# A change to a kernel

A Trainium2 kernel in Tile. Each change is traced through the code before it is run; then its result is given, and at the end why.

## The inputs

The reference program's inputs, by name, type and shape:

~~~text
x: float32 [4, 512, 512]
ctx_1024: float32 [4, 512, 256]
g_xattn: float32 [4]
g_ffn: float32 [4]
L0_xattn_in_proj_w: float32 [512, 256]
L0_xattn_conv_w: float32 [512, 1, 4]
L0_xattn_conv_b: float32 [512]
L0_xattn_x_proj_w: float32 [48, 512]
L0_xattn_dt_proj_w: float32 [512, 16]
L0_xattn_dt_proj_b: float32 [512]
L0_xattn_A_log: float32 [512, 16]
L0_xattn_D: float32 [512]
L0_ffn_w_gate: float32 [512, 2048]
L0_ffn_w_up: float32 [512, 2048]
L0_ffn_w_down: float32 [2048, 512]
L1_xattn_Wq: float32 [128, 256]
L1_xattn_bq: float32 [128]
L1_xattn_Wk: float32 [128, 256]
L1_xattn_bk: float32 [128]
L1_ffn_gate_w: float32 [1408, 512]
L1_ffn_up_w: float32 [1408, 512]
L1_ffn_down_w: float32 [512, 1408]
L1_ffn_gate_s: float32 [1408]
L1_ffn_up_s: float32 [1408]
L1_ffn_down_s: float32 [512]
L2_xattn_in_proj_w: float32 [512, 256]
L2_xattn_conv_w: float32 [512, 4]
L2_xattn_conv_b: float32 [512]
L2_xattn_x_proj_w: float32 [48, 512]
L2_xattn_dt_proj_w: float32 [512, 16]
L2_xattn_dt_proj_b: float32 [512]
L2_xattn_A_log: float32 [512, 16]
L2_xattn_D: float32 [512]
L2_ffn_gate_w: float32 [512, 1536]
L2_ffn_up_w: float32 [512, 1536]
L2_ffn_down_w: float32 [1536, 512]
L2_ffn_gate_scale: float32 [1536]
L2_ffn_up_scale: float32 [1536]
L2_ffn_down_scale: float32 [512]
L3_xattn_Wq: float32 [512, 2048]
L3_xattn_Wk: float32 [256, 2048]
L3_xattn_Wv: float32 [256, 2048]
L3_xattn_Wo: float32 [2048, 512]
L3_xattn_gq: float32 [128]
L3_xattn_gk: float32 [128]
L3_ffn_w1: float32 [2048, 512]
L3_ffn_b1: float32 [2048]
L3_ffn_gamma: float32 [2048]
L3_ffn_beta: float32 [2048]
L3_ffn_w2: float32 [512, 2048]
L3_ffn_b2: float32 [512]
~~~

## The kernel

This version passes the check below.

~~~python
import math
from contextlib import ExitStack
import concourse.bass as bass
import concourse.tile as tile
from concourse import mybir
from concourse._compat import with_exitstack
from concourse.masks import make_identity
F32 = mybir.dt.float32
FR = mybir.dt.float32r
BF = mybir.dt.bfloat16
F8 = mybir.dt.float8e4
I32 = mybir.dt.int32
AF = mybir.ActivationFunctionType
ALU = mybir.AluOpType
AX = mybir.AxisListType
PSUM = bass.MemoryType.PSUM
DRAM = bass.MemoryType.DRAM
ADD, SUB, MUL = ALU.add, ALU.subtract, ALU.mult
B, S, D, CD = 4, 512, 512, 256
NT = S // 128
NST = 16
HEADS = 16
EPS = 1e-5
MAGIC = 1.5 * 2.0**23
LP_K = 0.0052326900274688853004
LP = [
    (1.0093577340282977199, 1.1060625023771559725),
    (-1.4247358406733458876, 2.7021038989313971821),
    (-2.3216866705878227242, 0.4324069044169433609),
    (-0.082251842358894131528, 3.2574691114714844395),
]
PAR_M = {"conv": 0, "cb": 16, "db": 20, "D": 24, "A": 28}
PAR_MW = 92
PAR_BQ, PAR_BK = 184, 185
PAR_G1, PAR_U1 = 186, 197
PAR_G2, PAR_U2 = 208, 220
PAR_GQ, PAR_GK = 232, 233
PAR_W = 234
@with_exitstack
def tile_flamingo(ctx: ExitStack, tc: tile.TileContext, I, out, phases=None):
    nc = tc.nc
    v, s, g, pe, sy = nc.vector, nc.scalar, nc.gpsimd, nc.tensor, nc.sync
    pool = lambda name, **k: ctx.enter_context(tc.tile_pool(name=name, **k))
    cp = pool("const", bufs=1)
    xp = pool("x", bufs=7)
    xtp = pool("xT", bufs=4)
    wp = pool("w", bufs=7)
    hp = pool("h", bufs=5)
    tp = pool("t", bufs=7)
    wrp = pool("wr", bufs=2)
    smp = pool("sm", bufs=6)
    dr = pool("dr", bufs=1, space=DRAM)
    mm_p = pool("mm", bufs=4, space=PSUM)
    acc_p = pool("acc", bufs=2, space=PSUM)
    mb_p = pool("mb", bufs=2, space=PSUM)
    uid = [0]
    def nm(base):
        uid[0] += 1
        return f"{base}_{uid[0]}"
    def T(p, shape, dt, tag):
        return p.tile(shape, dt, tag=tag, name=nm(tag))
    def mmps():
        return T(mm_p, [128, 512], F32, "mm")
    def accps():
        return T(acc_p, [128, 512], F32, "acc")
    def mbps():
        return T(mb_p, [128, 512], F32, "mb")
    def t2():
        return T(tp, [128, 512], F32, "t2")
    def small(n):
        return T(smp, [128, n], F32, "sm")
    def fg():
        return tc.high_priority(offset=1_000_000)
    ident = cp.tile([128, 128], F32, name="ident")
    make_identity(nc, ident)
    ident_b = cp.tile([128, 128], BF, name="ident_b")
    v.tensor_copy(ident_b, ident)
    mhalf = cp.tile([128, 4], F32, name="mhalf")
    g.memset(mhalf, -0.5)
    ones = cp.tile([128, 1], F32, name="ones")
    v.memset(ones, 1.0)
    par = cp.tile([128, PAR_W], F32, name="par")
    sy.dma_start(par, I["par"])
    lpb = cp.tile([128, 4], F32, name="lpb")
    for i in range(4):
        v.memset(lpb[:, i : i + 1], LP[i][0])
    gt = cp.tile([128, 8], F32, name="gt")
    sy.dma_start(gt[:, 0:4], I["g_xattn"].partition_broadcast(128))
    sy.dma_start(gt[:, 4:8], I["g_ffn"].partition_broadcast(128))
    tg = cp.tile([128, 8], F32, name="tg")
    s.activation(tg, gt, AF.Tanh)
    tgh = cp.tile([128, 8], F32, name="tgh")
    v.tensor_scalar(tgh, tg, 0.5, None, op0=MUL)
    nA, cw, cb = [], [], []
    for l in range(2):
        o = l * PAR_MW
        a = cp.tile([128, 64], F32, name=f"nA{l}")
        s.activation(a, par[:, o + PAR_M["A"] : o + PAR_M["A"] + 64], AF.Exp)
        v.tensor_scalar(a, a, -1.0, None, op0=MUL)
        nA.append(a)
        c = cp.tile([128, 20], F32, name=f"cw{l}")
        v.tensor_scalar(c, par[:, o : o + 20], 0.5, None, op0=MUL)
        cw.append(c)
    hg1 = cp.tile([128, 11], F32, name="hg1")
    v.tensor_scalar(hg1, par[:, PAR_G1 : PAR_G1 + 11], 0.5, None, op0=MUL)
    gu1 = cp.tile([128, 11], F32, name="gu1")
    v.tensor_tensor(gu1, hg1, par[:, PAR_U1 : PAR_U1 + 11], op=MUL)
    hg2 = cp.tile([128, 12], F32, name="hg2")
    v.tensor_scalar(hg2, par[:, PAR_G2 : PAR_G2 + 12], 0.5, None, op0=MUL)
    gu2 = cp.tile([128, 12], F32, name="gu2")
    v.tensor_tensor(gu2, hg2, par[:, PAR_U2 : PAR_U2 + 12], op=MUL)
    gqk = cp.tile([128, 1], F32, name="gqk")
    v.scalar_tensor_tensor(
        gqk, par[:, PAR_GQ : PAR_GQ + 1], 1.0 / math.sqrt(128.0), par[:, PAR_GK : PAR_GK + 1], op0=MUL, op1=MUL
    )
    ds = []
    for i, (n, c) in enumerate((("L1_ds", 5), ("L2_ds", 6))):
        r = cp.tile([128, 512], F32, name=f"ds{i}")
        sy.dma_start(r, I[n].partition_broadcast(128))
        v.tensor_scalar(r, r, tg[:, c : c + 1], None, op0=MUL)
        ds.append(r)
    scr = {}
    def dram(key, shape, dt):
        t = dr.tile(shape, dt, name=nm("d" + key), tag=nm("d"))
        return t
    def split(dst, src, raw_in_psum=False, lo_eng=None):
        s.copy(dst[:, 0], src)
        (lo_eng or v).tensor_tensor(dst[:, 1], src, dst[:, 0], op=SUB)
    def unit(kind, i, cols=512):
        t = T(wp, [128, 2, cols], FR, "w")
        key = (kind, i)
        if key not in scr:
            raw = T(wrp, [128, 512], F32, "wr")
            sy.dma_start(raw[:, :cols], I[kind][i])
            split(t, raw[:, :cols], lo_eng=g)
            scr[key] = dram(kind, [128, 2 * cols], F32)
            sy.dma_start(scr[key], t.rearrange("p a c -> p (a c)").bitcast(F32))
        else:
            sy.dma_start(t.rearrange("p a c -> p (a c)").bitcast(F32), scr[key])
        return t
    def unit8(kind, pair):
        t = T(wp, [128, 2, 512], FR, "w")
        key = (kind, pair)
        if key not in scr:
            for j in range(2):
                raw = T(wrp, [128, 512], F32, "wr")
                sy.dma_start(raw, I[pair[j][0]][pair[j][1]])
                m = t2()
                v.tensor_scalar(m.bitcast(I32), raw.bitcast(I32), 0x7F800000, None, op0=ALU.bitwise_and)
                v.tensor_scalar(m, m, 2.0**-6, 1.5 * 2.0**20, op0=ALU.max, op1=MUL)
                v.tensor_tensor(raw, raw, m, op=ADD)
                v.tensor_tensor(t[:, j], raw, m, op=SUB)
            scr[key] = dram(kind, [128, 1024], F32)
            sy.dma_start(scr[key], t.rearrange("p a c -> p (a c)").bitcast(F32))
        else:
            sy.dma_start(t.rearrange("p a c -> p (a c)").bitcast(F32), scr[key])
        return t
    def unit_dtw(l):
        t = T(wp, [128, 2, 512], FR, "w")
        raw = T(wrp, [128, 512], F32, "wr")
        sy.dma_start(raw[:80], I[f"M{l}_dtw"])
        s.copy(t[:80, 0], raw[:80])
        v.tensor_tensor(t[32:48, 0], raw[32:48], t[32:48, 0], op=SUB)
        return t
    def rsqrt(a, n):
        g.tensor_tensor(a, a, mhalf[:, :n], op=ALU.pow)
    def mm3(ps, lh, ll, rh, rl, start, stop):
        pe.matmul(ps, lh, rh, start=start, stop=False)
        pe.matmul(ps, lh, rl, start=False, stop=False)
        pe.matmul(ps, ll, rh, start=False, stop=stop)
    xsc = [dr.tile([128, 512], F32, name=f"xsc{i}", tag=f"xsc{i}") for i in range(16)]
    def load_x(b, first=False):
        xs = []
        for t in range(NT):
            x = T(xp, [128, 512], F32, "x")
            sy.dma_start(x, I["x"][b * NT + t] if first else xsc[b * NT + t])
            xs.append(x)
        return xs
    def store_x(b, xs):
        for t in range(NT):
            sy.dma_start(xsc[b * NT + t], xs[t])
    def ln_stats(xs):
        n = len(xs)
        st = small(6 * n)
        mv = small(2 * n)
        for t in range(n):
            v.bn_stats(st[:, 6 * t : 6 * t + 6], xs[t])
            v.bn_aggr(mv[:, 2 * t : 2 * t + 2], st[:, 6 * t : 6 * t + 6])
        rs = small(2 * n)
        mv2 = mv.rearrange("p (t c) -> p t c", c=2)
        v.tensor_scalar(rs[:, :n], mv2[:, :, 1], EPS, None, op0=ADD)
        rsqrt(rs[:, :n], n)
        v.scalar_tensor_tensor(rs[:, n:], mv2[:, :, 0], -1.0, rs[:, :n], op0=MUL, op1=MUL)
        return rs, mv
    def ln(xs):
        rs, _ = ln_stats(xs)
        zs = []
        for t in range(len(xs)):
            z = t2()
            s.activation(z, xs[t], AF.Identity, scale=rs[:, t : t + 1], bias=rs[:, len(xs) + t : len(xs) + t + 1])
            zs.append(z)
        return zs
    def ln_T(xs):
        zs = ln(xs)
        r = []
        for k in range(4):
            ps = accps()
            for t in range(NT):
                pe.transpose(ps[:, t * 128 : t * 128 + 128], zs[t][:, k * 128 : k * 128 + 128], ident)
            u = T(xtp, [128, 2, 512], FR, "xT")
            split(u, ps)
            r.append(u)
        return r
    def down(b, xs, hs, ws, upd):
        for t in range(NT):
            ps = accps()
            n = len(hs)
            c = slice(t * 128, t * 128 + 128)
            for i in range(n):
                mm3(ps, hs[i][:, 0, c], hs[i][:, 1, c], ws[i][:, 0], ws[i][:, 1], i == 0, i == n - 1)
            upd(xs[t], ps)
    def upd_tg(col):
        def f(x, ps):
            v.scalar_tensor_tensor(x, ps, col, x, op0=MUL, op1=ADD)
        return f
    def upd_ds(rep):
        def f(x, ps):
            q = t2()
            v.tensor_tensor(q, ps, rep, op=MUL)
            g.tensor_tensor(x, x, q, op=ADD)
        return f
    ysc = {}
    def mamba_pre(l, b, mp):
        M = lambda tag, shape=(128, 512), dt=F32: T(mp, list(shape), dt, tag)
        po = l * PAR_MW
        cu = [unit("ctxT", 2 * b + k) for k in range(2)]
        iw = [unit(f"M{l}_in", k) for k in range(2)]
        xw = unit(f"M{l}_xp", 0, cols=320)
        us = []
        xd = mbps()
        for d in range(4):
            ps = mbps()
            c = slice(d * 128, d * 128 + 128)
            for k in range(2):
                mm3(ps, iw[k][:, 0, c], iw[k][:, 1, c], cu[k][:, 0], cu[k][:, 1], k == 0, k == 1)
            cv = M("mt")
            s.activation(cv, ps, AF.Identity, scale=cw[l][:, d * 4 + 3 : d * 4 + 4], bias=cw[l][:, 16 + d : 17 + d])
            for j in (1, 2, 3):
                v.scalar_tensor_tensor(
                    cv[:, j:], ps[:, : 512 - j], cw[l][:, d * 4 + 3 - j : d * 4 + 4 - j], cv[:, j:], op0=MUL, op1=ADD
                )
            th = M("mt")
            s.activation(th, cv, AF.Tanh)
            u = M("du")
            v.scalar_tensor_tensor(u, th, 1.0, cv, op0=ADD, op1=MUL)
            us.append(u)
            uu = M("mu", (128, 2, 512), FR)
            split(uu, u, lo_eng=g)
            c = slice(d * 80, d * 80 + 80)
            mm3(xd[:80], xw[:, 0, c], xw[:, 1, c], uu[:, 0], uu[:, 1], d == 0, d == 3)
        xf = M("mt")
        s.copy(xf[:80], xd[:80])
        st = M("st", dt=FR)
        s.copy(st[:80], xd[:80])
        v.tensor_tensor(st[64:80], xd[64:80], st[64:80], op=SUB)
        bcd = dram("bc", [32, 512], F32)
        sy.dma_start(bcd[0:16], xf[16:32])
        sy.dma_start(bcd[16:32], xf[48:64])
        dw = unit_dtw(l)
        dts, ys = [], []
        for d in range(4):
            ps = mbps()
            pe.matmul(ps, dw[:80, 0, d * 128 : d * 128 + 128], st[:80], start=True, stop=True)
            db = par[:, po + PAR_M["db"] + d : po + PAR_M["db"] + d + 1]
            t = M("mt")
            s.activation(t, ps, AF.Abs, bias=db)
            dt = M("dt")
            s.activation(dt, ps, AF.Relu, bias=db)
            s.activation(t, t, AF.Exp, scale=-1.0)
            ac = t
            for i in range(4):
                q = M("mt")
                s.activation(q, t, AF.Square, bias=lpb[:, i : i + 1])
                if i == 0:
                    ac = M("ma")
                    v.scalar_tensor_tensor(ac, q, LP[i][1], t, op0=ADD, op1=MUL)
                else:
                    v.scalar_tensor_tensor(ac, q, LP[i][1], ac, op0=ADD, op1=MUL)
            v.scalar_tensor_tensor(dt, ac, LP_K, dt, op0=MUL, op1=ADD)
            dts.append(dt)
            y = M("y")
            g.tensor_scalar(y, us[d], par[:, po + PAR_M["D"] + d : po + PAR_M["D"] + d + 1], 0.0, op0=MUL, op1=ADD)
            ys.append(y)
            v.tensor_tensor(us[d], dt, us[d], op=MUL)
        return l, b, bcd, us, dts, ys
    def mamba_scan(state, mp, red):
        l, b, bcd, us, dts, ys = state
        M = lambda tag, shape=(128, 512), dt=F32: T(mp, list(shape), dt, tag)
        for n in range(NST):
            bc = M("bc", (128, 2, 512))
            sy.dma_start(bc, bcd.rearrange("(c n) l -> n c l", c=2)[n].partition_broadcast(128))
            for d in range(4):
                ps = mbps()
                s.activation(ps, dts[d], AF.Exp, scale=nA[l][:, d * 16 + n : d * 16 + n + 1])
                db = M("db")
                g.tensor_tensor(db, us[d], bc[:, 0], op=MUL)
                v.tensor_tensor_scan(ps, ps, db, 0.0, MUL, ADD)
                v.tensor_tensor(db, ps, bc[:, 1], op=MUL)
                red(d).tensor_tensor(ys[d], ys[d], db, op=ADD)
        for d in range(4):
            ysc[l, b, d] = dram("y", [128, 512], F32)
            sy.dma_start(ysc[l, b, d], ys[d])
    def xmamba(l, b, xs):
        zs = ln(xs)
        for d in range(4):
            th = t2()
            s.activation(th, zs[d], AF.Tanh, scale=0.5)
            v.scalar_tensor_tensor(zs[d], th, 1.0, zs[d], op0=ADD, op1=MUL)
            y = t2()
            sy.dma_start(y, ysc[l, b, d])
            g.tensor_tensor(zs[d], zs[d], y, op=MUL)
        for t in range(NT):
            ps = accps()
            for d in range(4):
                pe.transpose(ps[:, d * 128 : d * 128 + 128], zs[d][:, t * 128 : t * 128 + 128], ident)
            col = tgh[:, 2 * l : 2 * l + 1]
            v.scalar_tensor_tensor(xs[t], ps, col, xs[t], op0=MUL, op1=ADD)
    def gate_up(xT, gh, uh, gl=None, ul=None):
        gp = mmps()
        up = mmps()
        for ps, wh, wl in ((gp, gh, gl), (up, uh, ul)):
            for k in range(4):
                c = slice(k * 128, k * 128 + 128)
                pe.matmul(ps, wh[:, c], xT[k][:, 0], start=k == 0, stop=False)
                pe.matmul(ps, wh[:, c], xT[k][:, 1], start=False, stop=wl is None and k == 3)
                if wl is not None:
                    pe.matmul(ps, wl[:, c], xT[k][:, 0], start=False, stop=k == 3)
        return gp, up
    def l0f(b, xs):
        xT = ln_T(xs)
        with tc.tile_pool(name=nm("r0"), bufs=4) as rp:
            for c in range(4):
                hf, ha = [], []
                for j in range(4):
                    wg = unit("L0_g", 4 * c + j)
                    wu = unit("L0_u", 4 * c + j)
                    gp, up = gate_up(xT, wg[:, 0], wu[:, 0], wg[:, 1], wu[:, 1])
                    h = rp.tile([128, 512], F32, tag="hf", name=nm("hf"), bufs=5)
                    s.activation(h, gp, AF.Tanh, scale=0.5)
                    v.scalar_tensor_tensor(h, h, 1.0, gp, op0=ADD, op1=MUL)
                    v.tensor_tensor(h, up, h, op=MUL)
                    a = rp.tile([128, 512], F32, tag="ha", name=nm("ha"), bufs=4)
                    s.activation(a, h, AF.Abs)
                    hf.append(h)
                    ha.append(a)
                cm = {}
                for i in range(4):
                    for j in range(i + 1, 4):
                        m = rp.tile([128, 512], BF, tag="cm", name=nm("cm"), bufs=8)
                        v.tensor_tensor(m, ha[i], ha[j], op=ALU.is_ge)
                        cm[i, j] = m
                hs = []
                for i, (p1, p2, o2, p3, o3, cmp, thr) in enumerate(
                    (
                        ((0, 1), (0, 2), ADD, (0, 3), ADD, ALU.is_ge, 2.0),
                        ((1, 2), (1, 3), ADD, (0, 1), SUB, ALU.is_ge, 1.0),
                        ((2, 3), (0, 2), SUB, (1, 2), SUB, ALU.is_ge, 0.0),
                        ((0, 3), (1, 3), ADD, (2, 3), ADD, ALU.is_le, 1.0),
                    )
                ):
                    m = rp.tile([128, 512], BF, tag="cm", name=nm("cm"), bufs=8)
                    v.tensor_tensor(m, cm[p1], cm[p2], op=o2)
                    v.tensor_tensor(m, m, cm[p3], op=o3)
                    v.scalar_tensor_tensor(hf[i], m, thr, hf[i], op0=cmp, op1=MUL)
                    u = T(hp, [128, 2, 512], FR, "h")
                    split(u, hf[i], lo_eng=g)
                    hs.append(u)
                ws = [unit("L0_d", 4 * c + j) for j in range(4)]
                down(b, xs, hs, ws, upd_tg(tgh[:, 4:5]))
    def act_mul(gp, up, hg, gu):
        h = t2()
        s.activation(h, gp, AF.Tanh, scale=hg)
        v.scalar_tensor_tensor(h, h, 1.0, gp, op0=ADD, op1=MUL)
        v.scalar_tensor_tensor(h, up, gu, h, op0=MUL, op1=MUL)
        u = T(hp, [128, 2, 512], FR, "h")
        split(u, h, lo_eng=g)
        return u
    def l1f(b, xs):
        xT = ln_T(xs)
        for blk in ((0, 1, 2, 3), (4, 5, 6, 7), (8, 9, 10)):
            hs = []
            for i in blk:
                wg = unit("L1_g", i)
                wu = unit("L1_u", i)
                gp, up = gate_up(xT, wg[:, 0], wu[:, 0], wg[:, 1], wu[:, 1])
                hs.append(act_mul(gp, up, hg1[:, i : i + 1], gu1[:, i : i + 1]))
            ws = [unit("L1_d", i) for i in blk]
            down(b, xs, hs, ws, upd_ds(ds[0]))
    def l2f(b, xs):
        xT = ln_T(xs)
        for blk in ((0, 1, 2, 3), (4, 5, 6, 7), (8, 9, 10, 11)):
            hs = []
            for i in blk:
                w = unit8("L2_gu", (("L2_g", i), ("L2_u", i)))
                gp, up = gate_up(xT, w[:, 0], w[:, 1])
                hs.append(act_mul(gp, up, hg2[:, i : i + 1], gu2[:, i : i + 1]))
            ws = [unit8("L2_d", (("L2_d", blk[2 * j]), ("L2_d", blk[2 * j + 1]))) for j in range(2)]
            for t in range(NT):
                ps = accps()
                c = slice(t * 128, t * 128 + 128)
                for i in range(4):
                    pe.matmul(ps, hs[i][:, 0, c], ws[i // 2][:, i % 2], start=i == 0, stop=False)
                    pe.matmul(ps, hs[i][:, 1, c], ws[i // 2][:, i % 2], start=False, stop=i == 3)
                upd_ds(ds[1])(xs[t], ps)
    def softmax_T(rp, q, k, emit, rq=None):
        pt = []
        for t in range(NT):
            ps = mmps()
            c = slice(t * 128, t * 128 + 128)
            mm3(ps, q[:, 0, c], q[:, 1, c], k[:, 0], k[:, 1], True, True)
            mx = small(4)
            v.tensor_reduce(mx[:, 0:1], ps, AX.X, ALU.max)
            r = rq[:, t : t + 1] if rq is not None else 1.0
            v.tensor_scalar(mx[:, 1:2], mx[:, 0:1], r, -1.0, op0=MUL, op1=MUL)
            p = rp.tile([128, 512], F32, tag="P", name=nm("P"), bufs=4)
            s.activation(p, ps, AF.Exp, scale=r, bias=mx[:, 1:2], accum_out=mx[:, 2:3])
            v.reciprocal(mx[:, 3:4], mx[:, 2:3])
            g.tensor_scalar(p, p, mx[:, 3:4], 0.0, op0=MUL, op1=ADD)
            pt.append(p)
        for kt in range(NT):
            ps = accps()
            for t in range(NT):
                pe.transpose(ps[:, t * 128 : t * 128 + 128], pt[t][:, kt * 128 : kt * 128 + 128], ident)
            u = rp.tile([128, 2, 512], FR, tag="pt", name=nm("pt"), bufs=2)
            split(u, ps)
            emit(kt, u)
    asc = {}
    def l1attn(b, rp):
        cu = [unit("ctxT", 2 * b + k) for k in range(2)]
        qk = []
        for j, (n, bc) in enumerate((("q", PAR_BQ), ("k", PAR_BK))):
            w = unit("L1_" + n, 0, cols=256)
            ps = mmps()
            for k in range(2):
                c = slice(k * 128, k * 128 + 128)
                mm3(ps, w[:, 0, c], w[:, 1, c], cu[k][:, 0], cu[k][:, 1], k == 0, k == 1)
            u = rp.tile([128, 2, 512], FR, tag=n, name=nm(n), bufs=2)
            bias = par[:, bc : bc + 1]
            s.activation(u[:, 0], ps, AF.Identity, bias=bias)
            v.scalar_tensor_tensor(u[:, 1], ps, bias, u[:, 0], op0=ADD, op1=SUB)
            qk.append(u)
        def emit(kt, u):
            asc[b, kt] = dram("at", [128, 1024], F32)
            sy.dma_start(asc[b, kt], u.rearrange("p a c -> p (a c)").bitcast(F32))
        softmax_T(rp, qk[0], qk[1], emit)
    def l1x(b, xs):
        xT = ln_T(xs)
        at = []
        for kt in range(4):
            t = T(wp, [128, 2, 512], FR, "w")
            sy.dma_start(t.rearrange("p a c -> p (a c)").bitcast(F32), asc[b, kt])
            at.append(t)
        down(b, xs, xT, at, upd_tg(tg[:, 1:2]))
    def l3x(b, xs):
        xT = ln_T(xs)
        with tc.tile_pool(name=nm("r3"), bufs=2) as rp:
            for qd in range(4):
                cu = [unit("ctxT", 2 * b + k) for k in range(2)]
                wv = [unit("L3_v", 2 * qd + k) for k in range(2)]
                vs = []
                for kt in range(NT):
                    ps = mmps()
                    c = slice(kt * 128, kt * 128 + 128)
                    for k in range(2):
                        mm3(ps, cu[k][:, 0, c], cu[k][:, 1, c], wv[k][:, 0], wv[k][:, 1], k == 0, k == 1)
                    u = rp.tile([128, 2, 512], FR, tag="v", name=nm("v"), bufs=4)
                    split(u, ps)
                    vs.append(u)
                wk = [unit("L3_k", 2 * qd + k) for k in range(2)]
                kn = []
                for kt in range(NT):
                    ps = mmps()
                    c = slice(kt * 128, kt * 128 + 128)
                    for k in range(2):
                        mm3(ps, cu[k][:, 0, c], cu[k][:, 1, c], wk[k][:, 0], wk[k][:, 1], k == 0, k == 1)
                    n = t2()
                    ss = small(8)
                    for j in range(4):
                        cj = slice(j * 128, j * 128 + 128)
                        s.activation(n[:, cj], ps[:, cj], AF.Square, accum_out=ss[:, j : j + 1])
                    v.tensor_scalar(ss[:, 4:8], ss[:, 0:4], 1.0 / 128, EPS, op0=MUL, op1=ADD)
                    rsqrt(ss[:, 4:8], 4)
                    v.tensor_tensor(
                        n.rearrange("p (j c) -> p j c", j=4),
                        ps.rearrange("p (j c) -> p j c", j=4),
                        ss[:, 4:8].unsqueeze(2).to_broadcast([128, 4, 128]),
                        op=MUL,
                    )
                    kn.append(n)
                outs = []
                for j in range(4):
                    hd = 4 * qd + j
                    ps = accps()
                    for kt in range(NT):
                        pe.transpose(ps[:, kt * 128 : kt * 128 + 128], kn[kt][:, j * 128 : j * 128 + 128], ident)
                    ku = rp.tile([128, 2, 512], FR, tag="k", name=nm("k"), bufs=2)
                    s.activation(ku[:, 0], ps, AF.Copy, scale=gqk)
                    v.scalar_tensor_tensor(ku[:, 1], ps, gqk, ku[:, 0], op0=MUL, op1=SUB)
                    wq = unit("L3_q", hd)
                    ps = mmps()
                    for k in range(4):
                        c = slice(k * 128, k * 128 + 128)
                        mm3(ps, wq[:, 0, c], wq[:, 1, c], xT[k][:, 0], xT[k][:, 1], k == 0, k == 3)
                    qu = rp.tile([128, 2, 512], FR, tag="q", name=nm("q"), bufs=2)
                    split(qu, ps)
                    sq = t2()
                    s.activation(sq, ps, AF.Square)
                    ps2 = mmps()
                    for t in range(NT):
                        pe.matmul(ps2[:, t : t + 1], sq[:, t * 128 : t * 128 + 128], ones, start=True, stop=True)
                    rq = small(4)
                    v.tensor_scalar(rq, ps2[:, 0:4], 1.0 / 128, EPS, op0=MUL, op1=ADD)
                    rsqrt(rq, 4)
                    po = mmps()
                    def emit(kt, u):
                        c = slice(j * 128, j * 128 + 128)
                        mm3(po, vs[kt][:, 0, c], vs[kt][:, 1, c], u[:, 0], u[:, 1], kt == 0, kt == 3)
                    softmax_T(rp, qu, ku, emit, rq)
                    ou = T(hp, [128, 2, 512], FR, "h")
                    split(ou, po)
                    outs.append(ou)
                ws = [unit("L3_o", 4 * qd + j) for j in range(4)]
                down(b, xs, outs, ws, upd_tg(tg[:, 3:4]))
    bl = {}
    def l3f_prep():
        for n in ("w1", "w2"):
            sm = T(cp, [128, 16], F32, "sum" + n)
            for i in range(16):
                raw = T(wrp, [128, 512], F32, "wr")
                sy.dma_start(raw, I["L3_" + n][i])
                s.activation(raw, raw, AF.Abs, accum_out=sm[:, i : i + 1])
            tot = T(cp, [128, 4], F32, "tot" + n)
            v.tensor_reduce(tot[:, 0:1], sm, AX.X, ADD)
            g.partition_all_reduce(tot[:, 1:2], tot[:, 0:1], channels=128, reduce_op=bass.bass_isa.ReduceOp.add)
            v.tensor_scalar(tot[:, 2:3], tot[:, 1:2], 1.0 / (2048 * 512), EPS, op0=MUL, op1=ALU.max)
            v.reciprocal(tot[:, 3:4], tot[:, 2:3])
            bl[n, "mean"] = tot[:, 2:3]
            for u in range(2):
                q = T(wp, [128, 8, 512], F8, "w")
                for i in range(8):
                    raw = T(wrp, [128, 512], F32, "wr")
                    sy.dma_start(raw, I["L3_" + n][8 * u + i])
                    v.tensor_scalar(raw, raw, tot[:, 3:4], 1.0, op0=MUL, op1=ALU.min)
                    v.tensor_scalar(raw, raw, -1.0, MAGIC, op0=ALU.max, op1=ADD)
                    v.tensor_scalar(q[:, i], raw, -MAGIC, None, op0=ADD, saturate=False)
                bl[n, u] = dram("q" + n, [128, 4096], F8)
                sy.dma_start(bl[n, u], q.rearrange("p a c -> p (a c)"))
    def act_quant_scale(x, n, apply_abs_in, out_sc, wmean):
        v.tensor_scalar(out_sc[:, 2:3], apply_abs_in, EPS, None, op0=ALU.max)
        v.reciprocal(out_sc[:, 3:4], out_sc[:, 2:3])
        v.tensor_scalar(out_sc[:, 0:1], out_sc[:, 3:4], 127.0, None, op0=MUL)
        v.scalar_tensor_tensor(out_sc[:, 1:2], out_sc[:, 2:3], 1.0 / 127.0, wmean, op0=MUL, op1=MUL)
    def l3f(b, lp, reps):
        b1r, gar, ber, b2r = reps
        xs = load_x(b)
        w1 = []
        w2 = []
        for u in range(2):
            t = T(wp, [128, 8, 512], F8, "w")
            sy.dma_start(t.rearrange("p a c -> p (a c)"), bl["w1", u])
            w1.append(t)
            t = T(wp, [128, 8, 512], F8, "w")
            sy.dma_start(t.rearrange("p a c -> p (a c)"), bl["w2", u])
            w2.append(t)
        rs, mv = ln_stats(xs)
        for t in range(NT):
            z = t2()
            v.tensor_scalar(z, xs[t], mv[:, 2 * t : 2 * t + 1], rs[:, t : t + 1], op0=SUB, op1=MUL)
            sc = small(8)
            v.tensor_reduce(sc[:, 4:5], z, AX.X, ALU.max, apply_absolute_value=True)
            act_quant_scale(z, 512, sc[:, 4:5], sc, bl["w1", "mean"])
            v.tensor_scalar(z, z, sc[:, 0:1], MAGIC, op0=MUL, op1=ADD)
            zb = T(lp, [128, 512], BF, "q16")
            v.tensor_scalar(zb, z, -MAGIC, 127.0, op0=ADD, op1=ALU.min)
            pb = T(acc_p, [128, 512], BF, "acc")
            for k in range(4):
                pe.transpose(pb[:, k * 128 : k * 128 + 128], zb[:, k * 128 : k * 128 + 128], ident_b)
            xq = T(lp, [128, 512], BF, "qT")
            s.copy(xq, pb)
            y = T(lp, [128, 2048], F32, "Y")
            for f in range(4):
                c = slice(f * 512, f * 512 + 512)
                ps = mmps()
                for k in range(4):
                    pe.matmul(
                        ps, xq[:, k * 128 : k * 128 + 128], w1[k // 2][:, (k % 2) * 4 + f], start=k == 0, stop=k == 3
                    )
                v.scalar_tensor_tensor(y[:, c], ps, sc[:, 1:2], b1r[:, c], op0=MUL, op1=ADD)
            s.activation(y, y, AF.Gelu)
            st = small(24)
            for f in range(4):
                v.bn_stats(st[:, 6 * f : 6 * f + 6], y[:, f * 512 : f * 512 + 512])
            m2 = small(8)
            v.bn_aggr(m2[:, 0:2], st)
            v.tensor_scalar(m2[:, 2:3], m2[:, 1:2], EPS, None, op0=ADD)
            rsqrt(m2[:, 2:3], 1)
            v.tensor_scalar(y, y, m2[:, 0:1], m2[:, 2:3], op0=SUB, op1=MUL)
            g.tensor_tensor(y, y, gar, op=MUL)
            g.tensor_tensor(y, y, ber, op=ADD)
            s2 = small(8)
            v.tensor_reduce(s2[:, 4:5], y, AX.X, ALU.max, apply_absolute_value=True)
            act_quant_scale(y, 2048, s2[:, 4:5], s2, bl["w2", "mean"])
            v.tensor_scalar(y, y, s2[:, 0:1], MAGIC, op0=MUL, op1=ADD)
            ps = mmps()
            for f in range(4):
                qb = T(lp, [128, 512], BF, "q16")
                v.tensor_scalar(qb, y[:, f * 512 : f * 512 + 512], -MAGIC, 127.0, op0=ADD, op1=ALU.min)
                pb = T(acc_p, [128, 512], BF, "acc")
                for k in range(4):
                    pe.transpose(pb[:, k * 128 : k * 128 + 128], qb[:, k * 128 : k * 128 + 128], ident_b)
                yq = T(lp, [128, 512], BF, "qT")
                s.copy(yq, pb)
                for k in range(4):
                    i = 4 * f + k
                    pe.matmul(ps, yq[:, k * 128 : k * 128 + 128], w2[i // 8][:, i % 8], start=i == 0, stop=i == 15)
            o = t2()
            v.scalar_tensor_tensor(o, ps, s2[:, 1:2], b2r, op0=MUL, op1=ADD)
            v.scalar_tensor_tensor(xs[t], o, tg[:, 7:8], xs[t], op0=MUL, op1=ADD)
            sy.dma_start(out[b * NT + t], xs[t])
    P = phases or "full"
    mctx = ExitStack()
    mp = mctx.enter_context(tc.tile_pool(name="m", bufs=4))
    mbufs = {"mt": 3, "mu": 1, "st": 1, "bc": 3, "db": 3, "ma": 1}
    _T = T
    def T(p, shape, dt, tag):
        if p is mp and tag in mbufs:
            return p.tile(shape, dt, tag=tag, name=nm(tag), bufs=mbufs[tag])
        return _T(p, shape, dt, tag)
    allg = lambda d: g
    split_red = lambda d: v if d % 2 else g
    def f01(b, nxt):
        with fg():
            xs = load_x(b, True)
            xmamba(0, b, xs)
            st = mamba_pre(*nxt, mp) if nxt else None
            l0f(b, xs)
            l1x(b, xs)
            l1f(b, xs)
            store_x(b, xs)
        if nxt:
            mamba_scan(st, mp, allg)
    def f23(b, nxt):
        with fg():
            xs = load_x(b)
            xmamba(1, b, xs)
            st = mamba_pre(*nxt, mp) if nxt else None
            l2f(b, xs)
            l3x(b, xs)
            store_x(b, xs)
        if nxt:
            mamba_scan(st, mp, allg)
    if P == "full":
        with fg():
            mamba_scan(mamba_pre(0, 0, mp), mp, split_red)
        with tc.tile_pool(name="ra", bufs=2) as rp:
            for b in range(B):
                l1attn(b, rp)
        f01(0, (0, 1))
        f01(1, (1, 0))
        f23(0, (0, 2))
        l3f_prep()
        f01(2, (1, 1))
        f23(1, (0, 3))
        f01(3, (1, 2))
        f23(2, (1, 3))
        mctx.close()
        f23(3, None)
        with tc.tile_pool(name="l3f", bufs=2) as lp:
            reps = []
            for n, w in (("b1", 2048), ("gamma", 2048), ("beta", 2048), ("b2", 512)):
                r = lp.tile([128, w], F32, name="rep" + n, bufs=1)
                sy.dma_start(r, I["L3_" + n].partition_broadcast(128))
                reps.append(r)
            for b in range(B):
                with fg():
                    l3f(b, lp, reps)
    else:
        xs = load_x(0, True)
        for ph in P.split(","):
            if ph == "m0":
                mamba_scan(mamba_pre(0, 0, mp), mp, split_red)
                xmamba(0, 0, xs)
            elif ph == "m2":
                mamba_scan(mamba_pre(1, 0, mp), mp, allg)
                xmamba(1, 0, xs)
            elif ph == "l0f":
                l0f(0, xs)
            elif ph == "l1x":
                with tc.tile_pool(name="ra", bufs=2) as rp:
                    l1attn(0, rp)
                l1x(0, xs)
            elif ph == "l1f":
                l1f(0, xs)
            elif ph == "l2f":
                l2f(0, xs)
            elif ph == "l3x":
                l3x(0, xs)
            elif ph == "l3f":
                store_x(0, xs)
                l3f_prep()
                mctx.close()
                with tc.tile_pool(name="l3f", bufs=2) as lp:
                    reps = []
                    for n, w in (("b1", 2048), ("gamma", 2048), ("beta", 2048), ("b2", 512)):
                        r = lp.tile([128, w], F32, name="rep" + n, bufs=1)
                        sy.dma_start(r, I["L3_" + n].partition_broadcast(128))
                        reps.append(r)
                    l3f(0, lp, reps)
        if "l3f" not in P:
            for t in range(NT):
                sy.dma_start(out[t], xs[t])
            mctx.close()
def _layout(i):
    import numpy as np
    o = {}
    o["x"] = i["x"].reshape(16, 128, 512)
    o["ctxT"] = i["ctx_1024"].transpose(0, 2, 1).reshape(8, 128, 512)
    o["g_xattn"] = i["g_xattn"]
    o["g_ffn"] = i["g_ffn"]
    col = lambda a: a.reshape(-1, 128).T
    cols = []
    for l, p in ((0, "L0_xattn_"), (1, "L2_xattn_")):
        o[f"M{l}_in"] = i[p + "in_proj_w"].T.reshape(2, 128, 512)
        xw = i[p + "x_proj_w"]
        xw = np.concatenate([xw[0:16], xw[16:32], xw[0:16], xw[32:48], xw[0:16]], 0).T
        o[f"M{l}_xp"] = xw.reshape(4, 128, 80).transpose(1, 0, 2).reshape(1, 128, 320)
        dw = np.zeros((80, 512), np.float32)
        for r in (0, 32, 64):
            dw[r : r + 16] = i[p + "dt_proj_w"].T
        o[f"M{l}_dtw"] = dw
        cols.append(i[p + "conv_w"].reshape(4, 128, 4).transpose(1, 0, 2).reshape(128, 16))
        cols += [col(i[p + "conv_b"]), col(i[p + "dt_proj_b"]), col(i[p + "D"])]
        cols.append(i[p + "A_log"].reshape(4, 128, 16).transpose(1, 0, 2).reshape(128, 64))
    cols += [col(i["L1_xattn_bq"]), col(i["L1_xattn_bk"])]
    cols += [col(i["L1_ffn_gate_s"]), col(i["L1_ffn_up_s"])]
    cols += [col(i["L2_ffn_gate_scale"]), col(i["L2_ffn_up_scale"])]
    cols += [col(i["L3_xattn_gq"]), col(i["L3_xattn_gk"])]
    o["par"] = np.concatenate(cols, 1)
    assert o["par"].shape == (128, PAR_W)
    def kblk(w):
        K, N = w.shape
        return w.reshape(K // 128, 128, N // 128, 128).transpose(2, 1, 0, 3).reshape(N // 128, 128, K)
    def quad(w):
        return w.reshape(512, 4, 128, 4).transpose(0, 1, 3, 2).reshape(512, 2048)
    o["L0_g"] = kblk(quad(i["L0_ffn_w_gate"]))
    o["L0_u"] = kblk(quad(i["L0_ffn_w_up"]))
    o["L0_d"] = i["L0_ffn_w_down"].reshape(4, 128, 4, 512).transpose(0, 2, 1, 3).reshape(16, 128, 512)
    o["L1_q"] = kblk(i["L1_xattn_Wq"].T)
    o["L1_k"] = kblk(i["L1_xattn_Wk"].T)
    o["L1_g"] = kblk(i["L1_ffn_gate_w"].T)
    o["L1_u"] = kblk(i["L1_ffn_up_w"].T)
    o["L1_d"] = i["L1_ffn_down_w"].T.reshape(11, 128, 512)
    o["L1_ds"] = i["L1_ffn_down_s"]
    o["L2_g"] = kblk(i["L2_ffn_gate_w"])
    o["L2_u"] = kblk(i["L2_ffn_up_w"])
    o["L2_d"] = i["L2_ffn_down_w"].reshape(12, 128, 512)
    o["L2_ds"] = i["L2_ffn_down_scale"]
    o["L3_q"] = kblk(i["L3_xattn_Wq"])
    for n in "kv":
        o["L3_" + n] = i["L3_xattn_W" + n].reshape(2, 128, 4, 512).transpose(2, 0, 1, 3).reshape(8, 128, 512)
    o["L3_o"] = i["L3_xattn_Wo"].reshape(16, 128, 512)
    o["L3_w1"] = i["L3_ffn_w1"].T.reshape(4, 128, 4, 512).transpose(0, 2, 1, 3).reshape(16, 128, 512)
    o["L3_w2"] = i["L3_ffn_w2"].T.reshape(16, 128, 512)
    for n in ("b1", "gamma", "beta", "b2"):
        o["L3_" + n] = i["L3_ffn_" + n]
    return {k: np.ascontiguousarray(a) for k, a in o.items()}
def build(arrays, phases=None):
    import concourse.bacc as bacc
    nc = bacc.Bacc("TRN2", target_bir_lowering=False, num_devices=1)
    ins = {
        k: nc.dram_tensor(f"in_{k}_dram", a.shape, mybir.dt.from_np(a.dtype), kind="ExternalInput").ap()
        for k, a in arrays.items()
    }
    out = nc.dram_tensor("out_0_dram", (16, 128, 512), F32, kind="ExternalOutput").ap()
    with tile.TileContext(nc) as tc:
        tile_flamingo(tc, ins, out, phases)
    return nc
def kernel(**inputs):
    import numpy as np
    from concourse.bass_utils import run_bass_kernel_spmd
    arrays = _layout({k: np.asarray(a) for k, a in inputs.items()})
    nc = build(arrays)
    r = run_bass_kernel_spmd(nc, [{f"in_{k}_dram": a for k, a in arrays.items()}], core_ids=[0])
    return r.results[0]["out_0_dram"].reshape(B, S, D)
~~~

## The check

Each version is built for the chip and then run in the instruction-level simulator with its race detector on. The run must end, and the outputs must be finite and agree with the reference within bounds. A version can fail by a data race, a semaphore race, a deadlock, NaN or inf, wrong values, a read of memory that it has not written, or a refusal by the build. The simulator fills memory that was never written with NaN and refuses most reads of bytes that still belong to an earlier tile. Tile gives a tile its slot at its first write; tiles of one tag take their slots in the order in which the code first writes them, while other ready work may be reordered; a deadlock over slots is found when the kernel is built. The race detector takes semaphore waits and drains, with what follows from them, as order. Queue order serves between TensorE's matmuls and transposes, except in the row-tile case below; on another engine it does not order a compute instruction's write after an earlier compute instruction's read, whatever the distance. It also counts as data races, when nothing orders them, two engines on one PSUM bank and 32-partition quadrant, reads included; two matmuls from different row tiles of one tiling mode into one bank and quadrant; and two Pool instructions in which different Q7 cores both read or both write the same 16 partitions, the cores being counted from each operand's start partition. A wait on an engine's compute instruction covers its earlier compute instructions. Most reads of SBUF or PSUM bytes last written under another tensor's name are refused, padding included.

## Change 1, to the kernel above

~~~diff
--- before.py
+++ after.py
@@ -412,7 +412,7 @@
                     pe.matmul(ps, hs[i][:, 0, c], ws[i // 2][:, i % 2], start=i == 0, stop=False)
                     pe.matmul(ps, hs[i][:, 1, c], ws[i // 2][:, i % 2], start=False, stop=i == 3)
                 upd_ds(ds[1])(xs[t], ps)
-    def softmax_T(rp, q, k, emit, rq=None):
+    def scores(rp, q, k, rq=None):
         pt = []
         for t in range(NT):
             ps = mmps()
@@ -427,6 +427,8 @@
             v.reciprocal(mx[:, 3:4], mx[:, 2:3])
             g.tensor_scalar(p, p, mx[:, 3:4], 0.0, op0=MUL, op1=ADD)
             pt.append(p)
+        return pt
+    def p_T(rp, pt, emit):
         for kt in range(NT):
             ps = accps()
             for t in range(NT):
@@ -452,7 +454,7 @@
         def emit(kt, u):
             asc[b, kt] = dram("at", [128, 1024], F32)
             sy.dma_start(asc[b, kt], u.rearrange("p a c -> p (a c)").bitcast(F32))
-        softmax_T(rp, qk[0], qk[1], emit)
+        p_T(rp, scores(rp, qk[0], qk[1]), emit)
     def l1x(b, xs):
         xT = ln_T(xs)
         at = []
@@ -464,10 +466,11 @@
     def l3x(b, xs):
         xT = ln_T(xs)
         with tc.tile_pool(name=nm("r3"), bufs=2) as rp:
-            for qd in range(4):
+            def kv(qd):
                 cu = [unit("ctxT", 2 * b + k) for k in range(2)]
                 wv = [unit("L3_v", 2 * qd + k) for k in range(2)]
-                vs = []
+                wk = [unit("L3_k", 2 * qd + k) for k in range(2)]
+                vs, kn = [], []
                 for kt in range(NT):
                     ps = mmps()
                     c = slice(kt * 128, kt * 128 + 128)
@@ -476,8 +479,6 @@
                     u = rp.tile([128, 2, 512], FR, tag="v", name=nm("v"), bufs=4)
                     split(u, ps)
                     vs.append(u)
-                wk = [unit("L3_k", 2 * qd + k) for k in range(2)]
-                kn = []
                 for kt in range(NT):
                     ps = mmps()
                     c = slice(kt * 128, kt * 128 + 128)
@@ -497,40 +498,56 @@
                         op=MUL,
                     )
                     kn.append(n)
-                outs = []
-                for j in range(4):
-                    hd = 4 * qd + j
-                    ps = accps()
-                    for kt in range(NT):
-                        pe.transpose(ps[:, kt * 128 : kt * 128 + 128], kn[kt][:, j * 128 : j * 128 + 128], ident)
-                    ku = rp.tile([128, 2, 512], FR, tag="k", name=nm("k"), bufs=2)
-                    s.activation(ku[:, 0], ps, AF.Copy, scale=gqk)
-                    v.scalar_tensor_tensor(ku[:, 1], ps, gqk, ku[:, 0], op0=MUL, op1=SUB)
-                    wq = unit("L3_q", hd)
-                    ps = mmps()
-                    for k in range(4):
-                        c = slice(k * 128, k * 128 + 128)
-                        mm3(ps, wq[:, 0, c], wq[:, 1, c], xT[k][:, 0], xT[k][:, 1], k == 0, k == 3)
-                    qu = rp.tile([128, 2, 512], FR, tag="q", name=nm("q"), bufs=2)
-                    split(qu, ps)
-                    sq = t2()
-                    s.activation(sq, ps, AF.Square)
-                    ps2 = mmps()
-                    for t in range(NT):
-                        pe.matmul(ps2[:, t : t + 1], sq[:, t * 128 : t * 128 + 128], ones, start=True, stop=True)
-                    rq = small(4)
-                    v.tensor_scalar(rq, ps2[:, 0:4], 1.0 / 128, EPS, op0=MUL, op1=ADD)
-                    rsqrt(rq, 4)
-                    po = mmps()
-                    def emit(kt, u):
-                        c = slice(j * 128, j * 128 + 128)
-                        mm3(po, vs[kt][:, 0, c], vs[kt][:, 1, c], u[:, 0], u[:, 1], kt == 0, kt == 3)
-                    softmax_T(rp, qu, ku, emit, rq)
-                    ou = T(hp, [128, 2, 512], FR, "h")
-                    split(ou, po)
-                    outs.append(ou)
-                ws = [unit("L3_o", 4 * qd + j) for j in range(4)]
-                down(b, xs, outs, ws, upd_tg(tg[:, 3:4]))
+                return vs, kn
+            def qk(hd, kn):
+                j = hd % 4
+                ps = accps()
+                for kt in range(NT):
+                    pe.transpose(ps[:, kt * 128 : kt * 128 + 128], kn[kt][:, j * 128 : j * 128 + 128], ident)
+                ku = rp.tile([128, 2, 512], FR, tag="k", name=nm("k"), bufs=2)
+                s.activation(ku[:, 0], ps, AF.Copy, scale=gqk)
+                v.scalar_tensor_tensor(ku[:, 1], ps, gqk, ku[:, 0], op0=MUL, op1=SUB)
+                wq = unit("L3_q", hd)
+                ps = mmps()
+                for k in range(4):
+                    c = slice(k * 128, k * 128 + 128)
+                    mm3(ps, wq[:, 0, c], wq[:, 1, c], xT[k][:, 0], xT[k][:, 1], k == 0, k == 3)
+                qu = rp.tile([128, 2, 512], FR, tag="q", name=nm("q"), bufs=2)
+                split(qu, ps)
+                sq = t2()
+                s.activation(sq, ps, AF.Square)
+                ps2 = accps()
+                for t in range(NT):
+                    pe.matmul(ps2[:, t : t + 1], sq[:, t * 128 : t * 128 + 128], ones, start=True, stop=True)
+                rq = small(4)
+                v.tensor_scalar(rq, ps2[:, 0:4], 1.0 / 128, EPS, op0=MUL, op1=ADD)
+                rsqrt(rq, 4)
+                return qu, ku, rq
+            def pv(hd, vs, pt):
+                po = mmps()
+                j = hd % 4
+                def emit(kt, u):
+                    c = slice(j * 128, j * 128 + 128)
+                    mm3(po, vs[kt][:, 0, c], vs[kt][:, 1, c], u[:, 0], u[:, 1], kt == 0, kt == 3)
+                p_T(rp, pt, emit)
+                ou = T(hp, [128, 2, 512], FR, "h")
+                split(ou, po)
+                return ou
+            vs, kn = kv(0)
+            nxt = qk(0, kn)
+            outs = []
+            for hd in range(HEADS):
+                pt = scores(rp, *nxt)
+                vh = vs
+                if hd < HEADS - 1:
+                    if hd % 4 == 3:
+                        vs, kn = kv(hd // 4 + 1)
+                    nxt = qk(hd + 1, kn)
+                outs.append(pv(hd, vh, pt))
+                if hd % 4 == 3:
+                    ws = [unit("L3_o", hd - 3 + j) for j in range(4)]
+                    down(b, xs, outs, ws, upd_tg(tg[:, 3:4]))
+                    outs = []
     bl = {}
     def l3f_prep():
         for n in ("w1", "w2"):
@@ -674,13 +691,13 @@
         f01(3, (1, 2))
         f23(2, (1, 3))
         mctx.close()
-        f23(3, None)
         with tc.tile_pool(name="l3f", bufs=2) as lp:
             reps = []
             for n, w in (("b1", 2048), ("gamma", 2048), ("beta", 2048), ("b2", 512)):
                 r = lp.tile([128, w], F32, name="rep" + n, bufs=1)
                 sy.dma_start(r, I["L3_" + n].partition_broadcast(128))
                 reps.append(r)
+            f23(3, None)
             for b in range(B):
                 with fg():
                     l3f(b, lp, reps)
~~~

### Trace

1. The hunks in order.
 - a: `softmax_T` becomes `scores` (tags "mm", "sm", "P") and `p_T` (tags "acc", "pt").
 - b: `l1attn` calls `p_T(rp, scores(...), emit)`.
 - c: in `l3x`, `kv(qd)` takes over the value and key projections, and the loads of `wk` move ahead of the value loop (tags "w", "wr", "mm", "v", "t2", "sm").
 - d: `qk(hd, kn)` builds `ku`, `qu`, `rq`; `ps2` moves from "mm" to "acc".
 - e: `pv(hd, vs, pt)` does the transposes of P and the product with v ("mm", "acc", "pt", "h").
 - f: a new loop over 16 heads issues scores of head hd, then `kv`/`qk` for the next head, then `pv` of head hd.
 - g: `f23(3, None)` moves inside the "l3f" pool, after the loads of `reps`.

2. Hunks a and b. In `l1attn` the order is scores of four tiles, then transposes, as before. `pt` holds 4 "P" tiles and the tag has `bufs=4`. The parameter `rq` keeps its default there. `scores(rp, *nxt)` gets `(qu, ku, rq)`, which matches `scores(rp, q, k, rq)`. The instructions and their order in this phase are unaltered, so this closes.

3. Hunk d, `ps2 = accps()`. Four matmuls each write one column of a [128, 512] F32 tile, every one with `start=True`. Each start clears bits over the bank, as the Trainium skill's PSUM page says, but no column accumulates a second time, so nothing is lost. Columns 0 to 3 are written before `v.tensor_scalar(rq, ps2[:, 0:4], ...)` reads them. The "acc" tag has 2 buffers. The earlier acc tile in `qk` is the key transpose, read by `s.activation` and `v.scalar_tensor_tensor` into `ku`, and released then. This closes by those readers.

4. Tags "k", "q" and "P" over the heads. When `qk(hd + 1)` writes `ku` and `qu`, head hd's pair is still live only for `scores(hd)`, which comes earlier in the code; two buffers suffice. P of head hd lives from `scores(hd)` to `pv(hd)`, and `scores(hd + 1)` comes after `pv(hd)`; four buffers suffice. In `pv`, `pt` for `u` has 2 buffers, each released by its `mm3`. These close.

5. Tag "t2" (7 buffers). `kn` is 4 tiles, plus `sq`. At hd = 3 the old `kn` was last read in `qk(3)`, issued during the trip hd = 2, so `kv(1)` can take those slots. Tag "w" (7): `cu`, `wv`, `wk` make 6 live, and `raw` sits in "wr". In `kv` none of these waits for later w tiles, and each is released by the projections, as long as the projections proceed.

6. Tag "v" (4 buffers): `u = rp.tile([128, 2, 512], FR, tag="v", name=nm("v"), bufs=4)`. Call the tiles v0 to v15. `kv(0)` writes v0 to v3 and fills all four slots. Who reads them? `emit` in `pv`: `mm3(po, vs[kt][:, 0, c], vs[kt][:, 1, c], ...)` for heads 0, 1, 2 and 3.
 Trip hd = 0: scores(0), qk(1), pv(0). v0 to v3 are read.
 Trip hd = 1 and hd = 2: likewise.
 Trip hd = 3: `pt = scores(rp, *nxt)`, `vh = vs`, then `hd % 4 == 3` gives `vs, kn = kv(1)`, then `qk(4, kn)`, and only then `pv(3, vh, pt)`.
 So v4, first written by `split(u, ps)` in `kv(1)`, needs the slot of v0, and v0's release needs the reads of `pv(3)`, which stand later in the code. The question is whether those reads can be scheduled ahead of v4's write, since other ready work may be reordered.

7. What `pv(3)` needs. Its first matmul writes `po = mmps()`, a tile of tag "mm", 4 buffers. Tiles of one tag are first written in code order. Between `scores(3)` and `po` of head 3 the code writes these mm tiles:
 - `kv(1)`, value loop: 4 tiles, m1 to m4;
 - `kv(1)`, key loop: 4 tiles, m5 to m8;
 - `qk(4)`: 1 tile, m9, for `wq`.
 So `po` is m10.
 m1 receives its `mm3` group, but its slot is released only after `s.copy(dst[:, 0], src)` and the subtraction of `split(u, ps)`, whose destination is v4. v4 has no slot. The same holds for m2 with v5, m3 with v6 and m4 with v7.

8. Running it by slots. After `scores(3)` its four mm tiles are freed by the max and the exponential. m1 to m4 then fill the four slots. m5 needs one of them and finds none, because m1 to m4 await v4 to v7. m10 stands behind m5 to m9 in the same tag. v4 awaits the reads of v0 in `pv(3)`, and these write m10. The cycle: v4 → `pv(3)` reads of v0 → `po` (m10) → m5 → release of m1 → `split` into v4.
 Could only part of the cycle hold? If v4 alone were delayed while the rest ran, m1 would still keep a slot, and m5 to m8 could cycle through others only if m2 to m4 were released; they await v5 to v7, whose slots belong to v1 to v3, also read last by `pv(3)`. No order escapes.

9. Could the transposes of `p_T` in `pv(3)` help? They write "acc" tiles and need P, which exists, but the acc tiles of `qk(4)` (the key transpose and `ps2`) precede them in tag order and need `kn` of `kv(1)`, which needs m5. So that side is blocked as well; and releasing v0 needs the `mm3` into `po` in any case.

10. Is the branch certain? `HEADS = 16`, so hd = 3 always takes it, in the first `f23(0, (0, 2))`, which calls `l3x`. No condition on data comes in. The old code issued all four heads' products before the next quarter's values, so four "v" buffers were enough there; now two generations overlap with room for one.

11. Hunk g, space. The "m" pool is closed before, with mt 6, mu 4, st 2, bc 12, db 6, ma 2, du 8, dt 8, y 8: 56 KiB. The "l3f" pool takes about 24 + 2 KiB for `reps`, 16 for Y, and 2 + 2 for q16 and qT: 46 KiB. Earlier `f23` calls run with "m" open beside "r3", so the peak does not rise. `out` rows are written by `l3f` from `xsc`, stored earlier by `store_x`. This closes.

12. Weighing. The splits, `ps2` in "acc", the K and Q buffers and the moved pool all close at the lines named. One fault stands, in step 8, and it is met on every schedule: the "v" slots of the next quarter await `pv` of the present one, which cannot get its PSUM tile until those slots are given. Slots are given while the kernel is built, so the cycle should be found there, as a deadlock, before any value is computed.

Verdict before the run: it deadlocks (chance of passing: 3 in 100).

### Result

The version deadlocked.

~~~text
DeadlockException: Deadlock detected!
Tile x_3135_11945 (needed by I-11946, InstDMACopy from kernel.py::176) is waiting for a slot of tag 'x' of pool 'x' (bufs=7); all of that tag's slots are held by x_1820_7011, x_1821_7013, x_1822_7015, x_1823_7017, x_3132_11939, x_3133_11941, x_3134_11943.
Tile v_2319_8817 (needed by I-8818, InstTensorCopy from kernel.py::127) is waiting for a slot of tag 'v' of pool 'r3_2139' (bufs=4); all of that tag's slots are held by v_2159_8197, v_2161_8207, v_2163_8217, v_2165_8227.
Tile mm_2326_8850 (needed by I-8851, InstMatmult from kernel.py::168) is waiting for a slot of tag 'mm' of pool 'mm' (bufs=4); all of that tag's slots are held by mm_2318_8810, mm_2320_8820, mm_2322_8830, mm_2324_8840.
Tile wr_2394_9140 (needed by I-9141, InstDMACopy from kernel.py::134) is waiting for a slot of tag 'wr' of pool 'wr' (bufs=2); all of that tag's slots are held by wr_2368_9018, wr_2372_9025.
Tile w_2367_9017 (needed by I-9020, InstTensorCopy from kernel.py::127) is waiting for a slot of tag 'w' of pool 'w' (bufs=7); all of that tag's slots are held by w_2300_8778, w_2301_8780, w_2310_8796, w_2314_8803, w_2340_8922, w_2359_9003, w_2363_9010.
If the tiles on a line above must be live at the same time, raise bufs= for their tag or give some of them another tag.
  line 809, in kernel: nc = build(arrays)
  line 802, in build: with tile.TileContext(nc) as tc:
~~~

## Trying a fix

Steps 6 to 8 found it: `v_2319_8817` is v4, its four slots held by v0 to v3; `mm_2326_8850` is m5, with m1 to m4 (`mm_2318_8810` to `mm_2324_8840`) holding the banks. Eight "v" buffers would add 16 KiB beside the open "m" pool, so the values must follow `pv(3)` instead.

~~~diff
--- before.py
+++ after.py
@@ -467,9 +467,8 @@
         xT = ln_T(xs)
         with tc.tile_pool(name=nm("r3"), bufs=2) as rp:
-            def kv(qd):
+            def values(qd):
                 cu = [unit("ctxT", 2 * b + k) for k in range(2)]
                 wv = [unit("L3_v", 2 * qd + k) for k in range(2)]
-                wk = [unit("L3_k", 2 * qd + k) for k in range(2)]
-                vs, kn = [], []
+                vs = []
                 for kt in range(NT):
                     ps = mmps()
@@ -480,4 +479,9 @@
                     split(u, ps)
                     vs.append(u)
+                return vs
+            def keys(qd):
+                cu = [unit("ctxT", 2 * b + k) for k in range(2)]
+                wk = [unit("L3_k", 2 * qd + k) for k in range(2)]
+                kn = []
                 for kt in range(NT):
                     ps = mmps()
@@ -499,5 +503,5 @@
                     )
                     kn.append(n)
-                return vs, kn
+                return kn
             def qk(hd, kn):
                 j = hd % 4
@@ -534,15 +538,16 @@
                 split(ou, po)
                 return ou
-            vs, kn = kv(0)
+            kn = keys(0)
             nxt = qk(0, kn)
             outs = []
             for hd in range(HEADS):
                 pt = scores(rp, *nxt)
-                vh = vs
                 if hd < HEADS - 1:
                     if hd % 4 == 3:
-                        vs, kn = kv(hd // 4 + 1)
+                        kn = keys(hd // 4 + 1)
                     nxt = qk(hd + 1, kn)
-                outs.append(pv(hd, vh, pt))
+                if hd % 4 == 0:
+                    vs = values(hd // 4)
+                outs.append(pv(hd, vs, pt))
                 if hd % 4 == 3:
                     ws = [unit("L3_o", hd - 3 + j) for j in range(4)]
~~~

`values(1)` now comes in trip hd = 4, after `pv(3)` has read v0 to v3, so every "v" slot is released by earlier code. `keys(1)` needs only "mm", "t2", "w" and "sm" slots, also released by earlier code. Pool sizes stay put; about 208 KiB is already claimed with "m" and "r3" open. Loading `cu` twice costs no extra live slot. The remaining risk is a hidden fault in the moved "l3f" pool or a race. Chance of passing: 88 in 100.

The patched version passed the check.

The pass confirms that the reordered calls remove the cycle, with every pool size kept; the patched version was not run on a chip. The patch cures the fault. It gives up issuing the next quarter's value products before `pv(3)` and loads `cu` twice a quarter. Two words go too far: "only" omits the "wr" tiles of each first `unit("L3_k", ...)`, and "must follow" rests on a space count, as no run tried eight "v" buffers.

## Why change 1 failed

The check's text gives the rule: tiles of one tag are first written in code order. A slot's last reads therefore cannot need a tile that can get its own slot only after the slot's next writer has run. Here `po` stands behind m5, and m5 waits for the splits that write v4 to v7. Before the change all four heads' products preceded the next quarter's values, so four "v" buffers served. The waiting "x", "wr" and "w" tiles are likely consequences: four of the held "w" tiles fit `cu` and `wk`, kept for the blocked key products.

On a chip. The build stops while the instructions are being ordered, so no program exists and nothing reaches a chip.

The trace in hindsight. The forecast was right. Steps 6 to 8 decided it, and the message shows m5 waiting while m1 to m4 hold the banks; by the code, `po` is the tenth "mm" tile after `scores(3)` (4 + 4 + 1 before it). The 56 KiB and 46 KiB of step 11 recount correctly, and the patched version passed with hunk g in place. One detail of step 9 is false: of the two "acc" tiles of `qk(4)` only the key transpose needs `kn`, while `ps2` reads `sq`, made from the "mm" tile m9, which queues behind m5. The conclusion of the step stands.

To carry over. When a loop is software-pipelined, check for each tag whether the code writes the next group's tiles before the last reads of the current group, with too few buffers for both, and whether those reads need a tile that cannot get its slot until the new group's writes are done. The two together make a deadlock.
